# A change to a kernel

A Trainium2 kernel in Tile. Each change is traced through the code before it is run; then its result is given, and at the end why.

## The inputs

The reference program's inputs, by name, type and shape:

~~~text
x: float32 [64, 128, 28, 28]
L0_conv_w1: float32 [128, 128, 3, 3]
L0_conv_w2: float32 [128, 128, 3, 3]
L0_conv_mask2: float32 [128, 128, 3, 3]
L0_conv_gamma1: float32 [128]
L0_conv_beta1: float32 [128]
L0_conv_gamma2: float32 [128]
L0_conv_beta2: float32 [128]
L1_conv_Wq: float32 [16, 128]
L1_conv_bq: float32 [16]
L1_conv_Wk: float32 [16, 128]
L1_conv_bk: float32 [16]
L1_conv_Wv: float32 [128, 128]
L1_conv_bv: float32 [128]
L1_conv_gamma: float32 [1]
L2_conv_norm_w: float32 [128]
L2_conv_norm_b: float32 [128]
L2_conv_W_in: float32 [320, 128]
L2_conv_conv_w: float32 [160, 4]
L2_conv_conv_b: float32 [160]
L2_conv_W_x: float32 [56, 160]
L2_conv_W_dt: float32 [160, 8]
L2_conv_b_dt: float32 [160]
L2_conv_A_log: float32 [160, 24]
L2_conv_D: float32 [160]
L2_conv_W_out: float32 [128, 160]
L2_conv_fusion_w: float32 [128, 128]
L2_conv_scale: float32 [1]
L3_conv_in_proj_w: float32 [64, 16]
L3_conv_conv_w: float32 [32, 4]
L3_conv_conv_b: float32 [32]
L3_conv_x_proj_w: float32 [33, 32]
L3_conv_dt_proj_w: float32 [32, 1]
L3_conv_dt_proj_b: float32 [32]
L3_conv_A_log: float32 [32, 16]
L3_conv_D: float32 [32]
L3_conv_out_proj_w: float32 [16, 32]
L3_conv_gn_gamma: float32 [128]
L3_conv_gn_beta: float32 [128]
~~~

## The kernel

This version passes the check below. Parts that the changes do not touch are left out, as marked.

~~~python
from contextlib import ExitStack
import concourse.bass as bass
import concourse.tile as tile
from concourse import bass_isa, mybir
from concourse.masks import make_identity
from concourse._compat import with_exitstack
F32 = mybir.dt.float32
BF16 = mybir.dt.bfloat16
AF = mybir.ActivationFunctionType
ALU = mybir.AluOpType
AX = mybir.AxisListType
PSUM = bass.MemoryType.PSUM
DRAM = bass.MemoryType.DRAM
C = 128
HW = 28
T = HW * HW
HT = T // 2
MAGIC = 12582912.0
BN_EPS = 1e-5
VEC = dict(
    gamma1=1, beta1=1, gamma2=1, beta2=1,
    att_gamma=1, bq=1, bk=1,
    norm_w=1, norm_b=1, cwA=4, cbA=1, bdtA=1, DA=1, cwB=4, cbB=1, bdtB=1, DB=1, scale=1, Alog=30,
    cbT=2, DT=2, gn_gamma=1, gn_beta=1,
# ... lines 25 to 31 left out
def columns(widths):
    at, out = 0, {}
    for name, w in widths.items():
        out[name] = (at, at + w)
        at += w
    return out, at
VEC_AT, NVEC = columns(VEC)
PK3_AT, NPK3 = columns(PK3)
PK4_AT, NPK4 = columns(PK4)
TOK_AT = columns(PK4 | PK4_TOK)[0]
def halves(ap):
    return ap.rearrange("p (h x) -> p h x", h=2)
@with_exitstack
def tile_kernel(ctx: ExitStack, tc: tile.TileContext, x, w1t, w2t, m2t, vecs, pk3, pk4, out):
    nc = tc.nc
    NB = x.shape[0]
    cpool = ctx.enter_context(tc.tile_pool(name="cpool", bufs=1))
    dram = ctx.enter_context(tc.tile_pool(name="dram", bufs=1, space=DRAM))
    vec = cpool.tile([C, NVEC], F32, name="vec")
    nc.sync.dma_start(vec, vecs)
    def v(name, i=0, p=C):
        a = VEC_AT[name][0] + i
        return vec[:p, a : a + 1]
    ident = cpool.tile([C, C], F32, name="ident")
    make_identity(nc, ident)
    eps = cpool.tile([C, 1], F32, name="eps")
    nc.vector.memset(eps, BN_EPS)
    x2d = [dram.tile([C, T], F32, name=f"x2d{b}") for b in range(NB)]
    utd = [dram.tile([C, 2, T], F32, name=f"utd{b}") for b in range(NB)]
    ztd = [dram.tile([C, 2, T], F32, name=f"ztd{b}") for b in range(NB)]
    c2d, s2, b2x15 = conv_block(tc, cpool, dram, x, w1t, w2t, m2t, v, eps)
    tables = Tables(tc)
# ... lines 64 to 66 left out
def bn_affine(nc, pool, stats, gamma, beta, unit, eps, name):
    mv = pool.tile([C, 2], F32, name=f"mv{name}")
    nc.vector.bn_aggr(mv, stats.rearrange("p n s -> p (n s)"))
    std = pool.tile([C, 1], F32, name=f"std{name}")
    nc.scalar.activation(std, mv[:, 1:2], AF.Sqrt, bias=eps, scale=unit * unit)
    rstd = pool.tile([C, 1], F32, name=f"rstd{name}")
    nc.vector.reciprocal(rstd, std)
    s = pool.tile([C, 1], F32, name=f"s{name}")
    nc.vector.tensor_scalar(s, rstd, gamma, unit, ALU.mult, ALU.mult)
    ms = pool.tile([C, 1], F32, name=f"ms{name}")
    nc.vector.tensor_mul(ms, mv[:, 0:1], s)
    b15 = pool.tile([C, 1], F32, name=f"b15{name}")
# ... lines 79 to 83 left out
    taps = [(0, 0)] + [(dy, dx) for dy in (-1, 0, 1) for dx in (-1, 0, 1) if (dy, dx) != (0, 0)]
    for half in range(2):
        acc = ps[:, half, :HT].rearrange("p (h w) -> p h w", w=HW)
# ... lines 87 to 97 left out
def conv_block(tc, cpool, dram, x, w1t, w2t, m2t, v, eps):
    nc = tc.nc
    NB = x.shape[0]
    GRP = 2
    c1d = [dram.tile([C, GRP, T], F32, name=f"c1d{b}") for b in range(NB // GRP)]
    c2d = [dram.tile([C, T], F32, name=f"c2d{b}") for b in range(NB)]
    with ExitStack() as ctx:
        wp = ctx.enter_context(tc.tile_pool(name="wq", bufs=1))
        big = ctx.enter_context(tc.tile_pool(name="cv", bufs=3))
        ps = ctx.enter_context(tc.tile_pool(name="cvps", bufs=4, space=PSUM))
        def quantised(name, src, mask, dtype):
            w = wp.tile([C, 9 * C], F32, name="w", tag="wtmp", bufs=2)
            nc.sync.dma_start(w, src)
            if mask is not None:
                m = wp.tile([C, 9 * C], F32, name="m", tag="wtmp2")
                nc.sync.dma_start(m, mask)
                nc.vector.scalar_tensor_tensor(w, m, 0.5, w, ALU.is_gt, ALU.mult)
            t = wp.tile([C, 9 * C], F32, name="t", tag="wtmp3", bufs=2)
            nc.scalar.activation(t, w, AF.Tanh)
            mx = wp.tile([C, 1], F32, name=f"mx{name}")
            nc.vector.tensor_reduce(mx, t, AX.X, ALU.max, apply_absolute_value=True)
            mxa = wp.tile([C, 1], F32, name=f"mxa{name}")
            nc.gpsimd.partition_all_reduce(mxa, mx, C, bass_isa.ReduceOp.max)
            r = wp.tile([C, 1], F32, name=f"r{name}")
            nc.vector.tensor_scalar(r, mxa, 2.0, None, ALU.mult)
            nc.vector.reciprocal(r, r)
            nc.vector.tensor_scalar(t, t, r, 0.5, ALU.mult, ALU.add)
            nc.vector.tensor_scalar(t, t, 15.0, MAGIC, ALU.mult, ALU.add)
            nc.vector.tensor_scalar(t, t, MAGIC, 2.0, ALU.subtract, ALU.mult)
            q = wp.tile([C, 9, C], dtype, name=f"q{name}")
            nc.vector.tensor_scalar(q.rearrange("p k c -> p (k c)"), t, 15.0, None, ALU.subtract)
            return q
        q1 = quantised("1", w1t, None, F32)
        q2 = quantised("2", w2t, m2t, BF16)
        st1 = wp.tile([C, NB * 2, 6], F32, name="st1")
        for g in range(NB // GRP):
            xt = big.tile([C, GRP, T], F32, name="xt")
            nc.sync.dma_start(xt, x[g * GRP : (g + 1) * GRP].rearrange("b c t -> c b t"))
            raw = big.tile([C, GRP, T], F32, name="raw")
            for k in range(GRP):
                acc = ps.tile([C, 2, 512], F32, name="acc")
                conv3x3(nc, acc, q1, xt[:, k, :])
                nc.scalar.copy(halves(raw[:, k, :]), acc[:, :, :HT])
                for h in range(2):
                    nc.vector.bn_stats(st1[:, (g * GRP + k) * 2 + h, :], raw[:, k, h * HT : (h + 1) * HT])
            nc.sync.dma_start(c1d[g], raw)
        s1, b1x15 = bn_affine(nc, wp, st1, v("gamma1"), v("beta1"), 1.0 / 15.0, eps, "1")
        s1x15 = wp.tile([C, 1], F32, name="s1x15")
        nc.vector.tensor_scalar(s1x15, s1, 15.0, None, ALU.mult)
        st2 = wp.tile([C, NB * 2, 6], F32, name="st2")
        for g in range(NB // GRP):
            ld = big.tile([C, GRP, T], F32, name="xt")
            nc.sync.dma_start(ld, c1d[g])
            act = big.tile([C, GRP, T], F32, name="act")
            nc.scalar.activation(act, ld, AF.Relu, bias=b1x15, scale=s1x15)
            nc.vector.tensor_scalar(act, act, 15.0, MAGIC, ALU.min, ALU.add)
            qa = big.tile([C, GRP, T], BF16, name="qa")
            nc.vector.tensor_scalar(qa, act, MAGIC, None, ALU.subtract)
            for k in range(GRP):
                acc = ps.tile([C, 2, 512], F32, name="acc")
                conv3x3(nc, acc, q2, qa[:, k, :])
                raw = big.tile([C, T], F32, name="raw2")
                nc.scalar.copy(halves(raw), acc[:, :, :HT])
                for h in range(2):
                    nc.vector.bn_stats(st2[:, (g * GRP + k) * 2 + h, :], raw[:, h * HT : (h + 1) * HT])
                nc.sync.dma_start(c2d[g * GRP + k], raw)
        s2, b2x15 = bn_affine(nc, cpool, st2, v("gamma2"), v("beta2"), 1.0 / 225.0, eps, "2")
    return c2d, s2, b2x15
class Tables:
    def __init__(self, tc):
        self.tc, self.load, self.since = tc, None, []
    def behind(self, ins, others):
        for o in others:
            self.tc.add_manual_dep(
                ins.ins, o.ins.name,
                mybir.DependencyInfo(mybir.DependencyClass.NoSync, mybir.DependencyReason.DATA), reason="table",
            )
    def act(self, *args, **kw):
        ins = self.tc.nc.scalar.activation(*args, **kw)
        if args[2] in (AF.Exp, AF.Ln, AF.Silu):
            if self.load is not None:
                self.behind(ins, [self.load])
            self.since.append(ins)
    def use(self, name):
        ins = self.tc.nc.scalar.preload_act_table_set(name)
        self.behind(ins, self.since or ([] if self.load is None else [self.load]))
        self.load, self.since = ins, []
EXP_LN = "natural_log_exp_and_others"
SILU = "silu_and_others"
def attention_and_mamba(tc, tables, x, c2d, s2, b2x15, x2d, utd, ztd, pk3, pk4, vec, v, ident, eps):
    nc = tc.nc
    act = tables.act
    NB = x.shape[0]
    NT, TP = 7, 112
    NQ, NG = 5, 6
    QT, ET = T // 4, T // 8
    dram = tc.tile_pool(name="dram3", bufs=2, space=DRAM)
    with ExitStack() as ctx:
        dram = ctx.enter_context(dram)
        wp = ctx.enter_context(tc.tile_pool(name="w3", bufs=1))
        pk = wp.tile([C, NPK3], F32, name="pk")
        nc.sync.dma_start(pk, pk3[:, :NPK3])
        def w(name, a=0, b=None, p=C):
            lo, hi = PK3_AT[name]
            return pk[:p, lo + a : (hi if b is None else lo + b)]
        mean_w = wp.tile([C, C], F32, name="mean_w")
        nc.vector.memset(mean_w, 1.0 / C)
        wxc = wp.tile([C, 256], F32, name="wxc")
        wz = wp.tile([C, 256], F32, name="wz")
        nc.sync.dma_start(wz, pk4[:, TOK_AT["Wz"][0] : TOK_AT["Wz"][1]])
        taps = wp.tile([C, 4, 160], F32, name="taps")
        winz = wp.tile([C, 160], F32, name="winz")
        nc.vector.tensor_scalar(winz, w("WinT", 160), v("norm_w"), None, ALU.mult)
        bias = wp.tile([C, 2, 5], F32, name="bias")
        with tc.tile_pool(name="w3t", bufs=1) as tp, tc.tile_pool(name="w3p", bufs=1, space=PSUM) as pp:
            tmp2 = tp.tile([C, 256], F32, name="tmp2")
            nc.sync.dma_start(wxc, pk4[:, TOK_AT["P1"][0] : TOK_AT["P1"][1]])
            nc.sync.dma_start(tmp2, pk4[:, TOK_AT["P2"][0] : TOK_AT["P2"][1]])
            nc.vector.tensor_mul(wxc, wxc, tmp2)
            cwr = tp.tile([C, 4, 160], F32, name="cwr")
            nc.sync.dma_start(cwr.rearrange("p k d -> p (k d)"), pk3[:, NPK3:])
            winx = tp.tile([C, 160], F32, name="winx")
            nc.vector.tensor_scalar(winx, w("WinT", 0, 160), v("norm_w"), None, ALU.mult)
            nc.vector.tensor_tensor(taps, cwr, winx.unsqueeze(1).broadcast_to([C, 4, 160]), ALU.mult)
            inb_ps = pp.tile([C, 512], F32, name="inb_ps")
            inb = tp.tile([C, 4], F32, name="inb")
            for i, at in enumerate((0, 160)):
                nc.tensor.matmul(
                    inb_ps[:, i : i + 1], lhsT=w("WinT", at, at + C), rhs=v("norm_b"), start=True, stop=True
                )
                nc.vector.tensor_copy(inb[:, i : i + 1], inb_ps[:, i : i + 1])
            for i, at in enumerate((128, 288)):
                for j in range(4):
                    nc.tensor.matmul(
                        inb_ps[32 * j : 32 * j + 32, 2 + i : 3 + i], lhsT=w("WinT", at, at + 32), rhs=v("norm_b"),
                        start=True, stop=True,
                    )
                nc.vector.tensor_copy(inb[:, 2 + i : 3 + i], inb_ps[:, 2 + i : 3 + i])
            sums = tp.tile([C, 2, 4], F32, name="sums")
            for i, part in enumerate("AB"):
                nc.vector.tensor_copy(sums[:, i, 0:1], v(f"cw{part}", 0))
                for k in range(1, 4):
                    nc.vector.tensor_add(sums[:, i, k : k + 1], sums[:, i, k - 1 : k], v(f"cw{part}", k))
                nc.vector.tensor_scalar(sums[:, i], sums[:, i], inb[:, 2 * i : 2 * i + 1], None, ALU.mult)
                nc.vector.tensor_add(bias[:, i, 0:1], sums[:, i, 3:4], v(f"cb{part}"))
                nc.vector.tensor_copy(bias[:, i, 1:2], inb[:, 2 * i + 1 : 2 * i + 2])
                for t in range(3):
                    nc.vector.tensor_scalar(
                        bias[:, i, 2 + t : 3 + t], sums[:, i, 2 - t : 3 - t], -1.0, None, ALU.mult
                    )
        p2 = ctx.enter_context(tc.tile_pool(name="p3", bufs=2))
        p1 = ctx.enter_context(tc.tile_pool(name="p3b", bufs=1))
        st = ctx.enter_context(tc.tile_pool(name="st3", bufs=3))
        pss = ctx.enter_context(tc.tile_pool(name="pss3", bufs=2, space=PSUM))
        psh = ctx.enter_context(tc.tile_pool(name="psh3", bufs=1, space=PSUM))
        psy = ctx.enter_context(tc.tile_pool(name="psy3", bufs=1, space=PSUM))
        def side_psum(p=C):
            return pss.tile([C, 2, 512], F32, name="side")[:p]
        def product(dst, terms):
            for h in range(2):
                for i, (lhsT, rhs) in enumerate(terms):
                    nc.tensor.matmul(
                        dst[:, h, :HT], lhsT=lhsT, rhs=rhs[:, h * HT : (h + 1) * HT],
                        start=(i == 0), stop=(i == len(terms) - 1),
                    )
        def quarters(dst, terms):
            for i, (lhsT, rhs) in enumerate(terms):
                for j in range(4):
                    nc.tensor.matmul(
                        dst[32 * j : 32 * j + 32], lhsT=lhsT, rhs=rhs[:, j * QT : (j + 1) * QT],
                        start=(i == 0), stop=(i == len(terms) - 1),
                    )
        def product_q(dst, a, lhsT4, rhs4):
            for h in range(2):
                nc.tensor.matmul(
                    dst[:, h, :HT], lhsT=a[0], rhs=a[1][:, h * HT : (h + 1) * HT], start=True, stop=False
                )
                for k in range(2):
                    nc.tensor.matmul(
                        dst[:, h, k * QT : (k + 1) * QT], lhsT=lhsT4(2 * h + k), rhs=rhs4, start=False, stop=(k == 1)
                    )
        A = wp.tile([C, NG * NQ], F32, name="A")
        a0 = VEC_AT["Alog"][0]
        act(A, vec[:, a0 : a0 + NG * NQ], AF.Exp)
        nc.vector.tensor_scalar(A, A, -1.0, None, ALU.mult)
        fold = wp.tile([C, 32], F32, name="fold")
        for r in range(4):
            nc.vector.tensor_copy(fold[32 * r : 32 * r + 32, :], ident[32 * r : 32 * r + 32, 32 * r : 32 * r + 32])
        def tmp(name, n=T):
            return p2.tile([C, n], F32, name=name, tag="tmp", bufs=7)
        def small(name):
            return p2.tile([C, QT], F32, name=name, tag="small", bufs=6)
        def before(b):
            raw = tmp("raw")
            nc.sync.dma_start(raw, c2d[b])
            idn = tmp("idn")
            nc.sync.dma_start(idn, x[b])
            nc.vector.scalar_tensor_tensor(raw, raw, s2, idn, ALU.mult, ALU.add)
            act(raw, raw, AF.Relu, bias=b2x15, scale=15.0)
            nc.vector.tensor_scalar(raw, raw, 15.0, MAGIC, ALU.min, ALU.add)
            x0 = p1.tile([C, T], F32, name="x0")
            nc.vector.tensor_scalar(x0, raw, MAGIC, 1.0 / 15.0, ALU.subtract, ALU.mult)
            qk = []
            for name, bq in (("WqT", "bq"), ("WkT", "bk")):
                acc = side_psum(16)
                product(acc, [(w(name), x0)])
                t = p1.tile([16, T], F32, name=name)
                act(halves(t), acc[:, :, :HT], AF.Identity, bias=v(bq, p=16))
                qk.append(t)
                yield
            qt, kt = qk
            vt_ps = side_psum(TP)
            for j in range(NT):
                nc.tensor.matmul(
                    vt_ps[:, j // 4, (j % 4) * C : (j % 4 + 1) * C],
                    lhsT=x0[:, j * TP : (j + 1) * TP], rhs=w("WvT"), start=True, stop=True,
                )
            vt = p1.tile([TP, NT, C], F32, name="vt")
            for h, n in ((0, 4), (1, 3)):
                nc.vector.tensor_tensor(
                    vt[:, 4 * h : 4 * h + n, :],
                    vt_ps[:, h, : n * C].rearrange("p (j c) -> p j c", c=C),
                    w("bv", p=TP).unsqueeze(1).broadcast_to([TP, n, C]),
                    ALU.add,
                )
            yield
            x1 = p2.tile([C, T], F32, name="x1", bufs=3)
            for i in range(NT):
                sc = side_psum(TP)
                product(sc, [(qt[:, i * TP : (i + 1) * TP], kt)])
                nmax = p2.tile([TP, 1], F32, name="nmax")
                nc.vector.tensor_reduce(nmax, sc[:, :, :HT], AX.XY, ALU.max, negate=True)
                e = p2.tile([TP, T], F32, name="e")
                den = p2.tile([TP, 1], F32, name="den")
                act(halves(e), sc[:, :, :HT], AF.Exp, bias=nmax, accum_out=den)
                rden = p2.tile([TP, 1], F32, name="rden")
                nc.vector.reciprocal(rden, den)
                diag = p2.tile([TP, TP], F32, name="diag")
                nc.vector.tensor_scalar(diag, ident[:TP, :TP], rden, None, ALU.mult)
                yield
                tr = side_psum(TP)
                for j in range(NT):
                    nc.tensor.matmul(
                        tr[:, j // 4, (j % 4) * TP : (j % 4 + 1) * TP],
                        lhsT=e[:, j * TP : (j + 1) * TP], rhs=diag, start=True, stop=True,
                    )
                et = p2.tile([TP, NT, TP], F32, name="et")
                for h, n in ((0, 4), (1, 3)):
                    act(
                        et[:, 4 * h : 4 * h + n, :],
                        tr[:, h, : n * TP].rearrange("p (j c) -> p j c", c=TP), AF.Copy,
                    )
                yield
                av = side_psum()[:, 0, :TP]
                for j in range(NT):
                    nc.tensor.matmul(av, lhsT=vt[:, j, :], rhs=et[:, j, :], start=(j == 0), stop=(j == NT - 1))
                cols = slice(i * TP, (i + 1) * TP)
                nc.vector.scalar_tensor_tensor(x1[:, cols], av, v("att_gamma"), x0[:, cols], ALU.mult, ALU.add)
            yield
            s = tmp("s")
            swapped = x1.rearrange("p (h w) -> p w h", w=HW)
            s_wh = s.rearrange("p (w h) -> p w h", h=HW)
            act(s[0:32], x1[0:32], AF.Copy)
            act(s[32:64], x1[32:64, ::-1], AF.Copy)
            act(s_wh[64:96], swapped[64:96], AF.Copy)
            act(s_wh[96:128], swapped[96:128, ::-1, ::-1], AF.Copy)
            acc = side_psum()
            product(acc, [(mean_w, s)])
            nc.vector.tensor_sub(halves(s), halves(s), acc[:, :, :HT])
            yield
            sq = tmp("sq")
            act(sq, s, AF.Square)
            acc = side_psum()
            product(acc, [(mean_w, sq)])
            act(halves(sq), acc[:, :, :HT], AF.Ln, bias=eps)
            act(sq, sq, AF.Exp, scale=-0.5)
            xn = tmp("xn", T + 3)
            nc.gpsimd.memset(xn[:, 0:3], 0.0)
            nc.gpsimd.tensor_tensor(xn[:, 3:], s, sq, ALU.mult)
            yield
            shifted = [xn[:, k : k + T] for k in range(4)]
            uA_ps = side_psum()
            product(uA_ps, [(taps[:, k, :C], shifted[k]) for k in range(4)])
            nc.vector.tensor_add(uA_ps[:, 0, 0:3], uA_ps[:, 0, 0:3], bias[:, 0, 2:5])
            uB_ps = side_psum()
            quarters(uB_ps[:, 0, :QT], [(taps[:, k, C:], shifted[k]) for k in range(4)])
            quarters(uB_ps[:, 1, :QT], [(winz[:, C:], shifted[3])])
            nc.vector.tensor_add(uB_ps[:32, 0, 0:3], uB_ps[:32, 0, 0:3], bias[:32, 1, 2:5])
            yield
            tables.use(SILU)
            uA = p2.tile([C, T], F32, name="uA")
            act(halves(uA), uA_ps[:, :, :HT], AF.Silu, bias=bias[:, 0, 0:1])
            zA_ps = side_psum()
            product(zA_ps, [(winz[:, :C], shifted[3])])
            uB = p2.tile([C, QT], F32, name="uB")
            act(uB, uB_ps[:, 0, :QT], AF.Silu, bias=bias[:, 1, 0:1])
            zB = p2.tile([C, QT], F32, name="zB")
            act(zB, uB_ps[:, 1, :QT], AF.Silu, bias=bias[:, 1, 1:2])
            zA = p2.tile([C, T], F32, name="zA")
            act(halves(zA), zA_ps[:, :, :HT], AF.Silu, bias=bias[:, 0, 1:2])
            tables.use(EXP_LN)
            yield
            acc = side_psum(56)
            product_q(acc, (w("WxA"), uA), lambda j: w("WxB", j * 56, (j + 1) * 56), uB)
            dbc = p1.tile([56, T], F32, name="dbc")
            act(halves(dbc), acc[:, :, :HT], AF.Copy)
            bcd = dram.tile([48, T], F32, name="bcd")
            nc.sync.dma_start(bcd, dbc[8:56])
            dt = dbc[:8]
            yield
            dud = dram.tile([2, 160, T], F32, name="dud")
            for i, part in enumerate("AB"):
                acc = side_psum()
                new, u = (tmp, uA) if i == 0 else (small, uB)
                if i == 0:
                    product(acc, [(w("WdtT", 0, C, 8), dt)])
                    acc, shape = acc[:, :, :HT], halves
                else:
                    quarters(acc[:, 0, :QT], [(w("WdtT", C, 160, 8), dt)])
                    acc, shape = acc[:, 0, :QT], lambda m: m
                b_dt = v(f"bdt{part}")
                ab = new("ab")
                act(shape(ab), acc, AF.Abs, bias=b_dt)
                pos = new("pos")
                nc.vector.tensor_scalar(shape(pos), acc, b_dt, 0.0, ALU.add, ALU.max)
                act(ab, ab, AF.Exp, scale=-1.0)
                w1 = new("w1")
                nc.vector.tensor_scalar(w1, ab, 1.0, None, ALU.add)
                nc.vector.scalar_tensor_tensor(ab, w1, 1.0, ab, ALU.subtract, ALU.subtract)
                act(w1, w1, AF.Ln)
                nc.gpsimd.tensor_tensor(pos, pos, ab, ALU.subtract)
                nc.gpsimd.tensor_tensor(pos, w1, pos, ALU.add)
                nc.gpsimd.tensor_tensor(ab, pos, u, ALU.mult)
                for m, src in enumerate((pos, ab)):
                    if i == 0:
                        nc.sync.dma_start(dud[m, :C], src)
                    else:
                        for j in range(4):
                            nc.sync.dma_start(
                                dud[m, C:, j * QT : (j + 1) * QT], src[32 * j : 32 * j + 32, :]
                            )
                yield
            return x1, (uA, uB), (zA, zB), bcd, dud
        def spread(tile, src):
            for r in range(4):
                nc.sync.dma_start(tile[32 * r : 32 * r + 32], src(r))
        def rows_bc(bcd, g):
            out = []
            for k, name in enumerate("BC"):
                t = p2.tile([C, T], F32, name=f"{name}r", bufs=2)
                n = 24 * k + 4 * g
                spread(t, lambda r: bcd[n + r : n + r + 1, :].broadcast_to([32, T]))
                out.append(t)
            return out
        def rows_d(dud, q):
            out = []
            for k, name in enumerate(("dr", "ur")):
                t = p2.tile([C, T], F32, name=name, bufs=NQ + 1)
                spread(t, lambda r: dud[k, 32 * q : 32 * q + 32, :])
                out.append(t)
            return out
        def scan(given, run):
            _, us, _, bcd, dud = given
            y = psy.tile([C, 2, 512], F32, name="y")
            d_rows = []
            bc_rows = [rows_bc(bcd, 0)]
            for q in range(NQ):
                d_rows.append(rows_d(dud, q))
            for g in range(NG):
                if g + 1 < NG:
                    bc_rows.append(rows_bc(bcd, g + 1))
                Bg, Cg = bc_rows[g]
                hs = []
                for q in range(NQ):
                    delta, du = d_rows[q]
                    k = g * NQ + q
                    h = st.tile([C, T], F32, name="h", bufs=7)
                    nc.gpsimd.tensor_tensor(h, du, Bg, ALU.mult)
                    if q in (2, 4):
                        a = psh.tile([C, 1024], F32, name="ah")[:, :T]
                        state = a
                    else:
                        a = st.tile([C, T], F32, name="a")
                        state = h if q % 2 else psh.tile([C, 1024], F32, name="ah")[:, :T]
                    act(a, delta, AF.Exp, scale=A[:, k : k + 1])
                    nc.vector.tensor_tensor_scan(state, a, h, 0.0, ALU.mult, ALU.add)
                    run(2)
                    (nc.gpsimd if q % 2 else nc.vector).tensor_tensor(h, state, Cg, ALU.mult)
                    hs.append(h)
                first, last = g == 0, g == NG - 1
                for hf in range(2):
                    for q in range(4):
                        nc.tensor.matmul(
                            y[32 * q : 32 * q + 32, hf, :HT], lhsT=fold, rhs=hs[q][:, hf * HT : (hf + 1) * HT],
                            start=first, stop=False, skip_group_check=True,
                        )
                for hf in range(2):
                    for j in range(4):
                        at = j * QT + hf * ET
                        nc.tensor.matmul(
                            y[32 * j : 32 * j + 32, hf, HT : HT + ET], lhsT=fold, rhs=hs[4][:, at : at + ET],
                            start=False, stop=last, skip_group_check=True,
                        )
            yA = p1.tile([C, T], F32, name="yA")
            nc.vector.scalar_tensor_tensor(halves(yA), halves(us[0]), v("DA"), y[:, :, :HT], ALU.mult, ALU.add)
            yB = p1.tile([C, QT], F32, name="yB")
            nc.vector.scalar_tensor_tensor(
                halves(yB), halves(us[1]), v("DB"), y[:, :, HT : HT + ET], ALU.mult, ALU.add
            )
            return yA, yB
        def after(b, given, ys):
            x1, _, zs = given[:3]
            for yo, z in zip(ys, zs):
                nc.gpsimd.tensor_tensor(yo, yo, z, ALU.mult)
            acc = side_psum()
            product_q(acc, (w("WoutA"), ys[0]), lambda j: w("WoutB", j * C, (j + 1) * C), ys[1])
            r = p1.tile([C, T], F32, name="r")
            r_hw = r.rearrange("p (h w) -> p w h", w=HW)
            back = r[:, ::-1]
            back_hw = r_hw[:, ::-1, ::-1]
            act(halves(r[0:32]), acc[0:32, :, :HT], AF.Copy)
            for h in range(2):
                act(back[32:64, h * HT : (h + 1) * HT], acc[32:64, h, :HT], AF.Copy)
                half = acc[:, h, :HT].rearrange("p (w h) -> p w h", h=HW)
                act(r_hw[64:96, h * 14 : (h + 1) * 14], half[64:96], AF.Copy)
                nc.vector.tensor_copy(back_hw[96:128, h * 14 : (h + 1) * 14], half[96:128])
            yield
            acc = side_psum()
            product(acc, [(w("fwT"), r)])
            x2 = p1.tile([C, T], F32, name="x2")
            nc.vector.scalar_tensor_tensor(halves(x2), acc[:, :, :HT], v("scale"), halves(x1), ALU.mult, ALU.add)
            nc.sync.dma_start(x2d[b], x2)
            yield
            for k, (dst, weight, bt) in enumerate(((utd, wxc, "cbT"), (ztd, wz, None))):
                accs = []
                for dh in range(2):
                    acc = side_psum()
                    product(acc, [(weight[:, dh * C : (dh + 1) * C], x2)])
                    accs.append(acc)
                if k == 0:
                    tables.use(SILU)
                for dh in range(2):
                    tok = tmp("tok")
                    act(halves(tok), accs[dh][:, :, :HT], AF.Silu, **(dict(bias=v(bt, dh)) if bt else {}))
                    nc.sync.dma_start(dst[b][:, dh, :], tok)
            tables.use(EXP_LN)
            yield
        given = {}
        def begin(b):
            given[b] = yield from before(b)
        def beside(b, ys):
            if b > 0:
                yield from after(b - 1, given.pop(b - 1), ys)
            if b + 1 < NB:
                yield from begin(b + 1)
        for _ in begin(0):
            pass
        ys = None
        for b in range(NB):
            steps = beside(b, ys)
            def run(n):
                for _ in range(n):
                    next(steps, None)
            ys = scan(given[b], run)
            for _ in steps:
                pass
        for _ in after(NB - 1, given.pop(NB - 1), ys):
            pass
def token_mamba(tc, tables, x2d, utd, ztd, pk4, v, ident, eps, out, NB):
    nc = tc.nc
    NPIX = NB * T
    G = 14
    NGRP = NPIX // (G * C)
    PX = G * C
    NS, ND, NK, DB = 16, 16, 8, 4
    NBLK = ND // DB
    F = DB * NS * G
    DG = DB * G
    chunks = [(g, min(4, G - g)) for g in range(0, G, 4)]
    dram = tc.tile_pool(name="dram4", bufs=1, space=DRAM)
    with ExitStack() as ctx:
        dram = ctx.enter_context(dram)
        wp = ctx.enter_context(tc.tile_pool(name="w4", bufs=1))
        A = wp.tile([C, 512], F32, name="A")
        pk = wp.tile([C, NPK4], F32, name="pk")
        nc.sync.dma_start(pk, pk4[:, :NPK4])
        ap = ctx.enter_context(tc.tile_pool(name="a4", bufs=2))
        p2 = ctx.enter_context(tc.tile_pool(name="p4", bufs=2))
        p1 = ctx.enter_context(tc.tile_pool(name="p4b", bufs=1))
        db = ctx.enter_context(tc.tile_pool(name="db4", bufs=5))
        cp = ctx.enter_context(tc.tile_pool(name="c4", bufs=4))
        xrp = ctx.enter_context(tc.tile_pool(name="xr4", bufs=4))
        ps = ctx.enter_context(tc.tile_pool(name="ps4", bufs=3, space=PSUM))
        psd = ctx.enter_context(tc.tile_pool(name="psd4", bufs=1, space=PSUM))
        psh = ctx.enter_context(tc.tile_pool(name="psh4", bufs=1, space=PSUM))
        psy = ctx.enter_context(tc.tile_pool(name="psy4", bufs=2, space=PSUM))
        def w(name, a=0, b=None):
            lo, hi = PK4_AT[name]
            return pk[:, lo + a : (hi if b is None else lo + b)]
        grp = wp.tile([C, C], F32, name="grp")
        nc.vector.memset(grp, 0.0)
        for i in range(4):
            nc.vector.memset(grp[32 * i : 32 * i + 32, 32 * i : 32 * i + 32], 1.0 / 32.0)
        ygd = [dram.tile([C, PX], F32, name=f"ygd{i}") for i in range(2)]
        act = tables.act
        act(A, w("Alog"), AF.Exp)
        nc.vector.tensor_scalar(A, A, -1.0, None, ALU.mult)
        def bank():
            return ps.tile([C, 512], F32, name="bank")
        xr = {}
        def finish_image(b):
            xo = xr.pop(b)
            stats = p2.tile([C, 2, 6], F32, name="stats")
            for h in range(2):
                nc.vector.bn_stats(stats[:, h, :], xo[:, h * HT : (h + 1) * HT])
            mv = p2.tile([C, 2], F32, name="mv")
            nc.vector.bn_aggr(mv, stats.rearrange("p n s -> p (n s)"))
            acc = bank()
            nc.tensor.matmul(acc[:, 0:1], lhsT=grp, rhs=mv[:, 0:1], start=True, stop=True)
            sm = p2.tile([C, 8], F32, name="sm", bufs=4)
            nc.vector.tensor_copy(sm[:, 0:1], acc[:, 0:1])
            nc.vector.tensor_sub(sm[:, 1:2], mv[:, 0:1], sm[:, 0:1])
            nc.vector.scalar_tensor_tensor(sm[:, 2:3], sm[:, 1:2], sm[:, 1:2], mv[:, 1:2], ALU.mult, ALU.add)
            acc2 = bank()
            nc.tensor.matmul(acc2[:, 0:1], lhsT=grp, rhs=sm[:, 2:3], start=True, stop=True)
            act(sm[:, 3:4], acc2[:, 0:1], AF.Ln, bias=eps)
            act(sm[:, 4:5], sm[:, 3:4], AF.Exp, scale=-0.5)
            nc.vector.tensor_mul(sm[:, 5:6], sm[:, 4:5], v("gn_gamma"))
            nc.vector.tensor_mul(sm[:, 6:7], sm[:, 0:1], sm[:, 5:6])
            nc.vector.tensor_sub(sm[:, 7:8], v("gn_beta"), sm[:, 6:7])
            nc.vector.tensor_scalar(sm[:, 0:1], sm[:, 5:6], -1.0, None, ALU.mult)
            nc.vector.tensor_scalar(sm[:, 1:2], sm[:, 7:8], -1.0, None, ALU.mult)
            res = p1.tile([C, T], F32, name="res")
            nc.sync.dma_start(res, x2d[b])
            e = p1.tile([C, T], F32, name="gate")
            act(e, xo, AF.Exp, bias=sm[:, 1:2], scale=sm[:, 0:1])
            act(e, e, AF.Ln, bias=1.0)
            act(e, e, AF.Exp, scale=-1.0)
            nc.vector.tensor_scalar(xo, xo, sm[:, 5:6], sm[:, 7:8], ALU.mult, ALU.add)
# ... lines 637 to 640 left out
        def load_rows(src, k, dh, g, n):
            lo, hi = k * PX + g * C, k * PX + (g + n) * C
            t = cp.tile([C, 512], F32, name="rows", bufs=6)
            for b in range(lo // T, (hi - 1) // T + 1):
                p, q = max(lo, b * T), min(hi, (b + 1) * T)
                nc.sync.dma_start(t[:, p - lo : q - lo], src[b][:, dh, p - b * T : q - b * T])
            return t
        group = {}
        def x_proj(k):
            BC = p2.tile([C, NK, 2 * NS, G], F32, name="BC")
            BCf = BC.rearrange("p t j g -> p (t j) g")
            acc = psd.tile([C, 512], F32, name="dt")
# ... lines 653 to 674 left out
            small = p2.tile([C, 2, NK, G], F32, name="small")
            nc.vector.tensor_copy(small[:, 0].rearrange("p t g -> p (t g)"), acc[:, : NK * G])
            prod = p1.tile([C, NK, NS, G], F32, name="w1")
# ... lines 678 to 687 left out
        def of_tg(m):
            return m.unsqueeze(2).broadcast_to([C, NK, ND, G])
        def delta_u(k, dh):
            small = group[k][1]
            delta = p2.tile([C, NK, ND, G], F32, name="delta")
# ... lines 693 to 695 left out
            u = p2.tile([C, NK, ND, G], F32, name="u")
# ... lines 697 to 710 left out
            e = p1.tile([C, NK, ND, G], F32, name="e")
# ... lines 712 to 714 left out
            w1 = p1.tile([C, NK, ND, G], F32, name="w1")
# ... lines 716 to 724 left out
            diag = p1.tile([C, NK, ND, G], F32, name="diag")
            nc.vector.tensor_tensor(diag, u, of_tg(small[:, 1]), ALU.mult)
            half[k, dh] = delta, u, diag
        def exps(k, dh, i):
            delta = half[k, dh][0]
            a = ap.tile([C, NK - 1, DB, NS, G], F32, name="a")
            for d in range(DB):
                for n in range(NS):
                    col = (dh * ND + i * DB + d) * NS + n
                    act(a[:, :, d, n, :], delta[:, 1:, i * DB + d, :], AF.Exp, scale=A[:, col : col + 1])
            return a
        def block(k, dh, i, a, ysb):
            BC = group[k][0]
# ... lines 738 to 741 left out
            def B(t):
                return BC[:, t, :NS, :].rearrange("p n g -> p (n g)").unsqueeze(1).broadcast_to([C, DB, NS * G])
            def Cc(t):
                return BC[:, t, NS:, :].rearrange("p n g -> p (n g)").unsqueeze(1).broadcast_to([C, DB, NS * G])
            def of_dg(m):
                return m.unsqueeze(2).broadcast_to([C, DB, NS, G])
            def inject(t):
                x = db.tile([C, DB, NS, G], F32, name="db")
                nc.gpsimd.tensor_tensor(
                    x, of_dg(du[:, t, ds, :]), BC[:, t, :NS, :].unsqueeze(1).broadcast_to([C, DB, NS, G]), ALU.mult
                )
                return x
            at = lambda t: a[:, t - 1]
            h = psh.tile([C, 1024], F32, name="h")[:, :F]
            h_d = h.rearrange("p (d x) -> p d x", d=DB)
            late = p1.tile([C, 2, DB, NS, G], F32, name="late")
# ... lines 758 to 767 left out
            y = psy.tile([C, 512], F32, name="y")[:, : NK * DG]
# ... lines 769 to 775 left out
        def gate(k, dh, ysb):
            yf = ysb.rearrange("p t d g -> p (t d) g")
            for g, n in chunks:
# ... lines 779 to 786 left out
                yg = cp.tile([C, 512], F32, name="yg", bufs=3)
# ... lines 788 to 791 left out
                else:
                    yg0 = cp.tile([C, 512], F32, name="yg", bufs=3)
# ... lines 794 to 801 left out
                    while at < lo + m:
                        b, o = divmod(at, T)
                        c = min(lo + m - at, T - o)
                        if b not in xr:
                            xr[b] = xrp.tile([C, T], F32, name="xr")
# ... lines 807 to 809 left out
            if dh == 1:
                for b in sorted(xr):
                    if (b + 1) * T <= (k + 1) * PX:
                        yield from finish_image(b)
                        yield
        def take(steps, n):
            for _ in range(n):
                next(steps, None)
        halves_ = [(k, dh) for k in range(NGRP) for dh in range(2)]
        for _ in x_proj(0):
            pass
        for _ in delta_u(0, 0):
# ... lines 822 to 824 left out
        for q, (k, dh) in enumerate(halves_):
            following = halves_[q + 1] if q + 1 < len(halves_) else None
            ysb = p1.tile([C, NK, ND, G], F32, name="ysb")
# ... lines 828 to 845 left out
        for _ in ends:
            pass
def pack(np, widths, parts):
    cols = []
    for name, width in widths.items():
        a = np.asarray(parts[name])
        a = a.reshape(a.shape[0], -1)
        assert a.shape[1] == width, name
        if a.shape[0] < C:
            a = np.concatenate([a, np.zeros((C - a.shape[0], width), np.float32)], 0)
        cols.append(a)
    return np.ascontiguousarray(np.concatenate(cols, 1))
def host_layout(np, i):
# ... lines 859 to 862 left out
    tail = lambda a: np.tile(a[C:], (4,) + (1,) * (a.ndim - 1))
# ... lines 864 to 866 left out
    vecs = dict(
        gamma1=f("L0_conv_gamma1"), beta1=f("L0_conv_beta1"), gamma2=f("L0_conv_gamma2"), beta2=f("L0_conv_beta2"),
        att_gamma=np.tile(f("L1_conv_gamma"), C), bq=f("L1_conv_bq"), bk=f("L1_conv_bk"),
# ... lines 870 to 872 left out
        scale=np.tile(L2("scale"), C),
        Alog=alog.reshape(5, 32, 6, 4).transpose(3, 1, 2, 0).reshape(C, 30),
        cbT=np.tile(L3("conv_b").reshape(2, 16), 8).T, DT=np.tile(L3("D").reshape(2, 16), 8).T,
        gn_gamma=L3("gn_gamma"), gn_beta=L3("gn_beta"),
    )
    def by_quarter(a):
        out = np.zeros((4, 32, 4, a.shape[1]), np.float32)
        for j in range(4):
            out[j, :, j] = a
        return out.reshape(C, -1)
    W_x, W_out = L2("W_x").T, L2("W_out").T
    p3 = dict(
        WqT=f("L1_conv_Wq").T, WkT=f("L1_conv_Wk").T, WvT=f("L1_conv_Wv").T, bv=full(f("L1_conv_bv")),
        WinT=L2("W_in").T, WxA=W_x[:C], WxB=by_quarter(W_x[C:]), WdtT=L2("W_dt").T,
        WoutA=W_out[:C], WoutB=by_quarter(W_out[C:]), fwT=L2("fusion_w").T,
    )
# ... lines 889 to 897 left out
        for dh in range(2):
# ... lines 899 to 917 left out
def kernel(**inputs):
# ... lines 919 to 923 left out
    given, args = {}, []
    for name, a in arrays.items():
        given[f"in_{name}"] = a
        args.append(nc.dram_tensor(f"in_{name}", a.shape, mybir.dt.from_np(a.dtype), kind="ExternalInput").ap())
    NB = arrays["x"].shape[0]
    out = nc.dram_tensor("out", (NB, C, T), F32, kind="ExternalOutput").ap()
# ... lines 930 to 934 left out
~~~

## The check

Each version is built for the chip and then run in the instruction-level simulator with its race detector on. The run must end, and the outputs must be finite and agree with the reference within bounds. A version can fail by a data race, a semaphore race, a deadlock, NaN or inf, wrong values, a read of memory that it has not written, or a refusal by the build. The simulator fills memory that was never written with NaN and refuses most reads of bytes that still belong to an earlier tile. Tile gives a tile its slot at its first write; tiles of one tag take their slots in the order in which the code first writes them, while other ready work may be reordered; a deadlock over slots is found when the kernel is built.

## Change 1, to the kernel above

~~~diff
--- before.py
+++ after.py
@@ -182,6 +182,12 @@
         ins = self.tc.nc.scalar.preload_act_table_set(name)
         self.behind(ins, self.since or ([] if self.load is None else [self.load]))
         self.load, self.since = ins, []
+def yield_all(steps):
+    while True:
+        try:
+            next(steps)
+        except StopIteration as end:
+            return end.value
 EXP_LN = "natural_log_exp_and_others"
 SILU = "silu_and_others"
 def attention_and_mamba(tc, tables, x, c2d, s2, b2x15, x2d, utd, ztd, pk3, pk4, vec, v, ident, eps):
@@ -248,11 +254,13 @@
         p2 = ctx.enter_context(tc.tile_pool(name="p3", bufs=2))
         p1 = ctx.enter_context(tc.tile_pool(name="p3b", bufs=1))
         st = ctx.enter_context(tc.tile_pool(name="st3", bufs=3))
-        pss = ctx.enter_context(tc.tile_pool(name="pss3", bufs=2, space=PSUM))
+        pss = ctx.enter_context(tc.tile_pool(name="pss3", bufs=1, space=PSUM))
         psh = ctx.enter_context(tc.tile_pool(name="psh3", bufs=1, space=PSUM))
         psy = ctx.enter_context(tc.tile_pool(name="psy3", bufs=1, space=PSUM))
         def side_psum(p=C):
             return pss.tile([C, 2, 512], F32, name="side")[:p]
+        def att_psum(p=C):
+            return pss.tile([C, 2, 512], F32, name="att")[:p]
         def product(dst, terms):
             for h in range(2):
                 for i, (lhsT, rhs) in enumerate(terms):
@@ -287,7 +295,7 @@
             return p2.tile([C, n], F32, name=name, tag="tmp", bufs=7)
         def small(name):
             return p2.tile([C, QT], F32, name=name, tag="small", bufs=6)
-        def before(b):
+        def attention(b):
             raw = tmp("raw")
             nc.sync.dma_start(raw, c2d[b])
             idn = tmp("idn")
@@ -299,14 +307,14 @@
             nc.vector.tensor_scalar(x0, raw, MAGIC, 1.0 / 15.0, ALU.subtract, ALU.mult)
             qk = []
             for name, bq in (("WqT", "bq"), ("WkT", "bk")):
-                acc = side_psum(16)
+                acc = att_psum(16)
                 product(acc, [(w(name), x0)])
                 t = p1.tile([16, T], F32, name=name)
                 act(halves(t), acc[:, :, :HT], AF.Identity, bias=v(bq, p=16))
                 qk.append(t)
                 yield
             qt, kt = qk
-            vt_ps = side_psum(TP)
+            vt_ps = att_psum(TP)
             for j in range(NT):
                 nc.tensor.matmul(
                     vt_ps[:, j // 4, (j % 4) * C : (j % 4 + 1) * C],
@@ -321,12 +329,13 @@
                     ALU.add,
                 )
             yield
-            x1 = p2.tile([C, T], F32, name="x1", bufs=3)
+            x1 = p2.tile([C, T], F32, name="x1", bufs=4)
             for i in range(NT):
-                sc = side_psum(TP)
+                sc = att_psum(TP)
                 product(sc, [(qt[:, i * TP : (i + 1) * TP], kt)])
                 nmax = p2.tile([TP, 1], F32, name="nmax")
                 nc.vector.tensor_reduce(nmax, sc[:, :, :HT], AX.XY, ALU.max, negate=True)
+                yield
                 e = p2.tile([TP, T], F32, name="e")
                 den = p2.tile([TP, 1], F32, name="den")
                 act(halves(e), sc[:, :, :HT], AF.Exp, bias=nmax, accum_out=den)
@@ -335,7 +344,7 @@
                 diag = p2.tile([TP, TP], F32, name="diag")
                 nc.vector.tensor_scalar(diag, ident[:TP, :TP], rden, None, ALU.mult)
                 yield
-                tr = side_psum(TP)
+                tr = att_psum(TP)
                 for j in range(NT):
                     nc.tensor.matmul(
                         tr[:, j // 4, (j % 4) * TP : (j % 4 + 1) * TP],
@@ -348,12 +357,13 @@
                         tr[:, h, : n * TP].rearrange("p (j c) -> p j c", c=TP), AF.Copy,
                     )
                 yield
-                av = side_psum()[:, 0, :TP]
+                av = att_psum()[:, 0, :TP]
                 for j in range(NT):
                     nc.tensor.matmul(av, lhsT=vt[:, j, :], rhs=et[:, j, :], start=(j == 0), stop=(j == NT - 1))
                 cols = slice(i * TP, (i + 1) * TP)
                 nc.vector.scalar_tensor_tensor(x1[:, cols], av, v("att_gamma"), x0[:, cols], ALU.mult, ALU.add)
-            yield
+            return x1
+        def inputs(x1):
             s = tmp("s")
             swapped = x1.rearrange("p (h w) -> p w h", w=HW)
             s_wh = s.rearrange("p (w h) -> p w h", h=HW)
@@ -376,25 +386,28 @@
             nc.gpsimd.tensor_tensor(xn[:, 3:], s, sq, ALU.mult)
             yield
             shifted = [xn[:, k : k + T] for k in range(4)]
-            uA_ps = side_psum()
-            product(uA_ps, [(taps[:, k, :C], shifted[k]) for k in range(4)])
-            nc.vector.tensor_add(uA_ps[:, 0, 0:3], uA_ps[:, 0, 0:3], bias[:, 0, 2:5])
             uB_ps = side_psum()
             quarters(uB_ps[:, 0, :QT], [(taps[:, k, C:], shifted[k]) for k in range(4)])
             quarters(uB_ps[:, 1, :QT], [(winz[:, C:], shifted[3])])
             nc.vector.tensor_add(uB_ps[:32, 0, 0:3], uB_ps[:32, 0, 0:3], bias[:32, 1, 2:5])
+            uB = p2.tile([C, QT], F32, name="uB")
+            zB = p2.tile([C, QT], F32, name="zB")
+            act(uB, uB_ps[:, 0, :QT], AF.Identity, bias=bias[:, 1, 0:1])
+            act(zB, uB_ps[:, 1, :QT], AF.Identity, bias=bias[:, 1, 1:2])
+            zA_ps = side_psum()
+            product(zA_ps, [(winz[:, :C], shifted[3])])
+            zA = p2.tile([C, T], F32, name="zA")
+            act(halves(zA), zA_ps[:, :, :HT], AF.Identity, bias=bias[:, 0, 1:2])
+            yield
+            uA_ps = side_psum()
+            product(uA_ps, [(taps[:, k, :C], shifted[k]) for k in range(4)])
+            nc.vector.tensor_add(uA_ps[:, 0, 0:3], uA_ps[:, 0, 0:3], bias[:, 0, 2:5])
             yield
             tables.use(SILU)
+            for m in (zA, uB, zB):
+                act(m, m, AF.Silu)
             uA = p2.tile([C, T], F32, name="uA")
             act(halves(uA), uA_ps[:, :, :HT], AF.Silu, bias=bias[:, 0, 0:1])
-            zA_ps = side_psum()
-            product(zA_ps, [(winz[:, :C], shifted[3])])
-            uB = p2.tile([C, QT], F32, name="uB")
-            act(uB, uB_ps[:, 0, :QT], AF.Silu, bias=bias[:, 1, 0:1])
-            zB = p2.tile([C, QT], F32, name="zB")
-            act(zB, uB_ps[:, 1, :QT], AF.Silu, bias=bias[:, 1, 1:2])
-            zA = p2.tile([C, T], F32, name="zA")
-            act(halves(zA), zA_ps[:, :, :HT], AF.Silu, bias=bias[:, 0, 1:2])
             tables.use(EXP_LN)
             yield
             acc = side_psum(56)
@@ -481,7 +494,7 @@
                         state = h if q % 2 else psh.tile([C, 1024], F32, name="ah")[:, :T]
                     act(a, delta, AF.Exp, scale=A[:, k : k + 1])
                     nc.vector.tensor_tensor_scan(state, a, h, 0.0, ALU.mult, ALU.add)
-                    run(2)
+                    run()
                     (nc.gpsimd if q % 2 else nc.vector).tensor_tensor(h, state, Cg, ALU.mult)
                     hs.append(h)
                 first, last = g == 0, g == NG - 1
@@ -528,39 +541,49 @@
             nc.vector.scalar_tensor_tensor(halves(x2), acc[:, :, :HT], v("scale"), halves(x1), ALU.mult, ALU.add)
             nc.sync.dma_start(x2d[b], x2)
             yield
-            for k, (dst, weight, bt) in enumerate(((utd, wxc, "cbT"), (ztd, wz, None))):
-                accs = []
+            toks = []
+            for dst, weight, bt in ((utd, wxc, "cbT"), (ztd, wz, None)):
                 for dh in range(2):
                     acc = side_psum()
                     product(acc, [(weight[:, dh * C : (dh + 1) * C], x2)])
-                    accs.append(acc)
-                if k == 0:
-                    tables.use(SILU)
-                for dh in range(2):
                     tok = tmp("tok")
-                    act(halves(tok), accs[dh][:, :, :HT], AF.Silu, **(dict(bias=v(bt, dh)) if bt else {}))
-                    nc.sync.dma_start(dst[b][:, dh, :], tok)
+                    toks.append((tok, dst[b][:, dh, :]))
+                    if len(toks) < 4:
+                        act(halves(tok), acc[:, :, :HT], AF.Identity, **(dict(bias=v(bt, dh)) if bt else {}))
+                yield
+            tables.use(SILU)
+            for i, (tok, dst) in enumerate(toks):
+                act(halves(tok), halves(tok) if i < 3 else acc[:, :, :HT], AF.Silu)
+                nc.sync.dma_start(dst, tok)
             tables.use(EXP_LN)
             yield
-        given = {}
-        def begin(b):
-            given[b] = yield from before(b)
-        def beside(b, ys):
+        x1s, given = {}, {}
+        def attend(b):
+            if b < NB:
+                x1s[b] = yield from attention(b)
+        def prepare(b, ys):
             if b > 0:
                 yield from after(b - 1, given.pop(b - 1), ys)
             if b + 1 < NB:
-                yield from begin(b + 1)
-        for _ in begin(0):
-            pass
+                given[b + 1] = yield from inputs(x1s.pop(b + 1))
+        for b in range(2):
+            for _ in attend(b):
+                pass
+        given[0] = yield_all(inputs(x1s.pop(0)))
         ys = None
         for b in range(NB):
-            steps = beside(b, ys)
-            def run(n):
-                for _ in range(n):
-                    next(steps, None)
+            one, two = prepare(b, ys), attend(b + 2)
+            count = 0
+            def run():
+                nonlocal count
+                if count % 2 == 0:
+                    next(one, None)
+                next(two, None)
+                count += 1
             ys = scan(given[b], run)
-            for _ in steps:
-                pass
+            for steps in (one, two):
+                for _ in steps:
+                    pass
         for _ in after(NB - 1, given.pop(NB - 1), ys):
             pass
 def token_mamba(tc, tables, x2d, utd, ztd, pk4, v, ident, eps, out, NB):
~~~

### Trace

1. The diff, hunk by hunk.
 - `yield_all` is added: it drains a generator and returns its value.
 - Pool `pss3` goes from `bufs=2` to `bufs=1`. A second tag `att` joins `side`, each `[C, 2, 512]` F32.
 - `before` becomes `attention`. Its five PSUM allocations move to `att`, `x1` goes from 3 to 4 buffers, a yield is added after `nmax`, and it returns `x1`.
 - `inputs(x1)` holds the rest. uB, zB and zA are evacuated with `AF.Identity` plus bias, `uA_ps` is made last, and Silu runs in place on zA, uB and zB.
 - `scan` calls `run()` once per (g, q).
 - In `after`, three toks are evacuated with Identity and the fourth stays in `acc`. One SILU section covers all four.
 - The driver has `attend(b + 2)` beside `prepare(b, ys)`, with `nonlocal count`.

2. PSUM space. Each `[C, 2, 512]` F32 tile is 4 KiB per partition, 2 banks. `side` 1 × 2, `att` 1 × 2, `ah` 1 × 2 and `y` 1 × 2 make 8 banks. The chip has 8. Before the change, `side` alone took 4 with its two buffers, so the sum is unchanged. The startup PSUM pool `w3p` sits in its own `with`, which closes earlier.

3. SBUF space, in bytes per partition, with small roundings.
 - `w3`: pk is 1816 columns (16+16+128+128+320+56+224+160+128+512+128), or 7264. With mean_w 512, wxc and wz 2048, taps 2560, winz 640 and about 300 for the rest: about 13.4 K.
 - `p3`: tmp 7 × 3148 ≈ 22.2 K, small 4.8 K, x1 4 × 3136 = 12544, e and et 12544, uA and zA 12544, uB and zB 3.2 K, Br and Cr 12544, dr and ur 12 × 3136 = 37632, diag and scalars 1.1 K. About 119.1 K.
 - `p3b`: seven tiles of 3136, vt 3584 and yB 784: about 26.3 K.
 - `st3`: (7 + 3) × 3136 = 31360.
 - `cpool`: about 1.0 K as far as printed.
 The total is near 191,100 bytes. The Trainium skill puts the usable size near 208 KiB, or 212,992 bytes. Only x1's 3136 is new. It fits.

4. Can tag `side`, with one slot, be asked for a second tile while the first still has later accesses in code order? That could be a slot deadlock. Generator `one` is the only user.
 - `inputs`: the first `acc` ends at `tensor_sub(halves(s), ...)`. The second ends at the Ln. `uB_ps` is last read by `act(zB, uB_ps[:, 1, :QT], AF.Identity, ...)`, and only then does `product(zA_ps, ...)` write. `zA_ps` ends at the zA Identity, before `product(uA_ps, ...)`. `uA_ps` ends at the uA Silu, before `side_psum(56)`.
 - Then the 56-row `acc` ends at the dbc copy. For part A the last read is the `pos` tensor_scalar, before part B's matmul.
 - `after`: the r copies, then x2, then toks 1 to 3, each evacuated inside its trip. The fourth `acc` crosses a yield and ends at `act(halves(tok), ... else acc[:, :, :HT], AF.Silu)`. No side tile is written between, as `two` uses only `att`.
 One slot is always enough in code order.

5. The same question for `att`. qt's acc ends at its Identity, kt's likewise, and vt_ps at the second tensor_tensor. In a trip of the i loop, `sc` is written, crosses the new yield, and is last read by `act(halves(e), sc..., AF.Exp, ...)`. `tr` starts after that and ends at the et copies, then `av` ends at the x1 update. `attend(b + 2)` is drained before the next `attend` begins, so two attentions never interleave. This closes on `for steps in (one, two): for _ in steps: pass`.

6. Live x1 tiles. During scan b there are x1(b-1), last read in after's second step; x1(b), held in `given[b]`; x1(b+1), read by `inputs`; and x1(b+2), being written. That is four against `bufs=4`. At b=0 it is x1(0), (1), (2). At b=1, x1(3) takes the fourth. At b=2, x1(4) wants x1(0)'s place. x1(0) was last read in `after(0)` during scan 1. Enough with margin.

7. The other shared tags under the new interleaving.
 - `tmp` (7): raw and idn live only within attention's first step. `one` holds at most four toks, or s, sq and xn, or xn then ab, pos and w1. A generous count is 4 + 2 = 6.
 - x0, WqT, WkT and vt (one slot each) belong to one attention at a time.
 - uA(b) is read at the end of scan b by the `v("DA")` line, while uA(b+1) is written during scan b: two of two.
 - zA(b-1) is read by the first lines of `after(b-1)`. zA(b+1) is first written later, in `inputs`, leaving zA(b) and zA(b+1): two. uB and zB behave the same.
 - yA (one slot): yA(b-1) must be finished with before scan b writes yA(b). The `after` step that reads it is the first `next(one)`, at count 0.
 - bcd and dud come from the DRAM pool `dram3`; those of images b and b+1 are live together.

8. Trip counts. `run` is called 6 × 5 = 30 times. `one` moves on even counts, 15 times. `after` has 5 yields and `inputs` 8, so 14 nexts exhaust it. `attention` has 3 + 7 × 3 = 24 yields, so 25 nexts. Both end inside the scan, and the drain loops cover any rest.

9. Does Python resolve the names? `count = 0` is a local of `attention_and_mamba` and `run` is nested there, so `nonlocal count` binds. `attend` contains `yield from`, so it is a generator even for b ≥ NB and then yields nothing. `x1s.pop(b + 1)` is evaluated lazily. At b=0 it finds x1s[1] from the opening loop; at b=3 it finds x1s[4], filled during scan 2. `given[0]` comes from `end.value`. At the last b, `prepare` runs only `after`, then the final `after` pops `given[NB - 1]`. `inputs` returns its parameter `x1`, which `after` unpacks from `given[:3]`.

10. Values. Silu(x + bias) becomes an Identity with the bias, stored in fp32, then Silu without it. The bias columns match the old ones: uB `bias[:, 1, 0:1]`, zB `bias[:, 1, 1:2]`, zA `bias[:, 0, 1:2]`. The three-column correction on `uB_ps[:32]` comes before the Identity. In `after`, toks 0 and 1 get `cbT` in the Identity; toks 2 and 3 have `bt` None. Tok 3 skips the Identity and needs no bias. The leftover `acc` is ztd's dh=1 result, matching `toks[3]`.

11. Activation tables. Could an attention Exp fall between a SILU load and the restore? Both SILU sections hold no yield between `tables.use(SILU)` and `tables.use(EXP_LN)`. Exps traced earlier are in `since`, so the load is behind them; later ones go behind the EXP_LN load. The in-place Silus pass through `act` and are listed too. Identity is not tracked, but the Trainium skill says cheap functions such as identity and copy are in every set. Every edge points backwards in code, so no cycle arises.

12. Reads before writes and accumulation. Tok 3's first write is the Silu from PSUM, before its DMA. uB, zB and zA are written by Identity before the in-place Silu. Matmul groups in `quarters` start once per quadrant and do not share columns with an open group, as the j targets are different quadrants and the two calls on `uB_ps` use different banks. `uA_ps` is moved whole.

13. bn_affine, conv3x3 and the other partly omitted functions are not touched. The new allocations all have a feasible code order, operands are ScalarE on PSUM or SBUF in fp32, and Tile tracks the dependencies. The riskiest access is the fourth tok's `acc`, held across a yield in a one-slot tag. It closes because `attention` allocates only from `att_psum`. No failure was found; the forecast is a pass.

Verdict before the run: it passes the check (chance of passing: 90 in 100).

### Result

The version passed the check. It also gave the right result on a Trainium2 chip.

## Why change 1 passed

A near version deadlocked:

~~~text
DeadlockException: Deadlock detected!
Tile side_5655 (needed by I-5656, InstMatmult from kernel.py::360) is waiting for a slot of tag 'side' (without tag= or offset=, a tile's tag is its name) of pool 'pss3' (bufs=2); all of that tag's slots are held by side_5618, side_5645.
Tile h_5937 (needed by I-5938, InstTensorTensor from kernel.py::484) is waiting for a slot of tag 'h' (without tag= or offset=, a tile's tag is its name) of pool 'st3' (bufs=7); all of that tag's slots are held by h_5735, h_5756, h_5780, h_5797, h_5835, h_5874, h_5917.
[cut]
~~~

From that version to this one (the hunks that bear on the fault; 3 others are left out):

~~~diff
--- before.py
+++ after.py
@@ -255,9 +255,11 @@
         p1 = ctx.enter_context(tc.tile_pool(name="p3b", bufs=1))
         st = ctx.enter_context(tc.tile_pool(name="st3", bufs=3))
-        pss = ctx.enter_context(tc.tile_pool(name="pss3", bufs=2, space=PSUM))
+        pss = ctx.enter_context(tc.tile_pool(name="pss3", bufs=1, space=PSUM))
         psh = ctx.enter_context(tc.tile_pool(name="psh3", bufs=1, space=PSUM))
         psy = ctx.enter_context(tc.tile_pool(name="psy3", bufs=1, space=PSUM))
         def side_psum(p=C):
             return pss.tile([C, 2, 512], F32, name="side")[:p]
+        def att_psum(p=C):
+            return pss.tile([C, 2, 512], F32, name="att")[:p]
         def product(dst, terms):
             for h in range(2):
@@ -330,5 +332,5 @@
             x1 = p2.tile([C, T], F32, name="x1", bufs=4)
             for i in range(NT):
-                sc = side_psum(TP)
+                sc = att_psum(TP)
                 product(sc, [(qt[:, i * TP : (i + 1) * TP], kt)])
                 nmax = p2.tile([TP, 1], F32, name="nmax")
@@ -356,5 +358,5 @@
                     )
                 yield
-                av = side_psum()[:, 0, :TP]
+                av = att_psum()[:, 0, :TP]
                 for j in range(NT):
                     nc.tensor.matmul(av, lhsT=vt[:, j, :], rhs=et[:, j, :], start=(j == 0), stop=(j == NT - 1))
@@ -389,8 +391,13 @@
             quarters(uB_ps[:, 1, :QT], [(winz[:, C:], shifted[3])])
             nc.vector.tensor_add(uB_ps[:32, 0, 0:3], uB_ps[:32, 0, 0:3], bias[:32, 1, 2:5])
+            uB = p2.tile([C, QT], F32, name="uB")
+            zB = p2.tile([C, QT], F32, name="zB")
+            act(uB, uB_ps[:, 0, :QT], AF.Identity, bias=bias[:, 1, 0:1])
+            act(zB, uB_ps[:, 1, :QT], AF.Identity, bias=bias[:, 1, 1:2])
             zA_ps = side_psum()
             product(zA_ps, [(winz[:, :C], shifted[3])])
             zA = p2.tile([C, T], F32, name="zA")
             act(halves(zA), zA_ps[:, :, :HT], AF.Identity, bias=bias[:, 0, 1:2])
+            yield
             uA_ps = side_psum()
             product(uA_ps, [(taps[:, k, :C], shifted[k]) for k in range(4)])
@@ -398,11 +405,8 @@
             yield
             tables.use(SILU)
-            act(zA, zA, AF.Silu)
+            for m in (zA, uB, zB):
+                act(m, m, AF.Silu)
             uA = p2.tile([C, T], F32, name="uA")
             act(halves(uA), uA_ps[:, :, :HT], AF.Silu, bias=bias[:, 0, 0:1])
-            uB = p2.tile([C, QT], F32, name="uB")
-            act(uB, uB_ps[:, 0, :QT], AF.Silu, bias=bias[:, 1, 0:1])
-            zB = p2.tile([C, QT], F32, name="zB")
-            act(zB, uB_ps[:, 1, :QT], AF.Silu, bias=bias[:, 1, 1:2])
             tables.use(EXP_LN)
             yield
@@ -539,21 +543,17 @@
             yield
             toks = []
-            def token_rows(k, dst, weight):
+            for dst, weight, bt in ((utd, wxc, "cbT"), (ztd, wz, None)):
                 for dh in range(2):
                     acc = side_psum()
                     product(acc, [(weight[:, dh * C : (dh + 1) * C], x2)])
-                    toks.append((acc, tmp("tok"), dst, dh))
-            token_rows(0, utd, wxc)
-            for acc, tok, dst, dh in toks:
-                act(halves(tok), acc[:, :, :HT], AF.Identity, bias=v("cbT", dh))
-            token_rows(1, ztd, wz)
-            yield
+                    tok = tmp("tok")
+                    toks.append((tok, dst[b][:, dh, :]))
+                    if len(toks) < 4:
+                        act(halves(tok), acc[:, :, :HT], AF.Identity, **(dict(bias=v(bt, dh)) if bt else {}))
+                yield
             tables.use(SILU)
-            for i, (acc, tok, dst, dh) in enumerate(toks):
-                if i < 2:
-                    act(tok, tok, AF.Silu)
-                else:
-                    act(halves(tok), acc[:, :, :HT], AF.Silu)
-                nc.sync.dma_start(dst[b][:, dh, :], tok)
+            for i, (tok, dst) in enumerate(toks):
+                act(halves(tok), halves(tok) if i < 3 else acc[:, :, :HT], AF.Silu)
+                nc.sync.dma_start(dst, tok)
             tables.use(EXP_LN)
             yield
~~~

The easiest place to break is a PSUM tile held across a `yield` while the other generator asks for a slot. In the near version both generators drew on `side` (bufs=2). `inputs` yielded with `uB_ps` and `uA_ps` unread; their readers are Silus behind `tables.use(SILU)`.

Counting ids from side_5618 (20 matmuls, an add, then zA's tile, two matmuls, tile and act) gives side_5645 as `uA_ps`. Its 8 matmuls and add give side_5655. By the hunk header, the matmul waiting at kernel.py::360 is that of `av`.

Before `tables.use(SILU)` is traced, `two` also traces the next `sc` and its Exp. `behind(ins, self.since)` puts the load behind that Exp, the Exp needs a slot first written after `av`'s, and the Silus that free the slots need the load. That closes a cycle. The `h` wait is likely a consequence.

Here `def att_psum` gives attention its own slot, so attention never asks for a `side` slot. `act(uB, uB_ps[:, 0, :QT], AF.Identity, ...)` and its zB twin free `uB_ps` without the SILU load, so `uA_ps` alone crosses the yield in the one `side` slot. The near version also held two token accumulators across a yield; the printed part of the message does not name that place. The fourth token's `acc` now crosses alone. The rule on slots comes from the message and the stated Tile behaviour.

The trace in hindsight. The forecast was right. Steps 4 and 5 decided it: in code order, each tag needs only its one slot.

Step 4, "Generator `one` is the only user", is false: the opening `yield_all(inputs(...))` and the final `after` use `side` too, both outside the scans.

Step 11, "Every edge points backwards in code, so no cycle arises", is false as an inference: the near version's table edges also point backwards, and a slot wait on a later reader closed the loop. What protects this version is that no `side` tile is requested by attention.

The recounted sums (8 banks, 1816 columns, 24, 5 and 8 yields, four x1) hold. The space total used widths inferred from `host_layout`, since the PK3 table is left out; the result settles that it fits.

To carry over. When two interleaved generators share a tile tag, list every tile still unread at each yield, and include the table-load edges that its readers wait on, before counting slots for the other generator.
